# A change to a kernel

A Trainium2 kernel in raw Bass. Each change is traced through the code before it is run; then its result is given, and at the end why.

## The inputs

From the reference program:

~~~python
kernel_name = 'mk_conv_seq_d2_conv_nhwc256_r2_77eefb'
~~~

The reference program's inputs, by name, type and shape:

~~~text
x: float32 [2, 128, 128, 128]
L0_conv_n1_g: float32 [128]
L0_conv_n1_b: float32 [128]
L0_conv_n2_g: float32 [128]
L0_conv_n2_b: float32 [128]
L0_conv_w1: float32 [2, 8, 16, 16]
L0_conv_b1: float32 [2, 8, 16]
L0_conv_w2: float32 [2, 8, 16, 16]
L0_conv_b2: float32 [2, 8, 16]
L0_conv_mw1: float32 [128, 512]
L0_conv_mb1: float32 [512]
L0_conv_mw2: float32 [512, 128]
L0_conv_mb2: float32 [128]
L1_conv_n1_g: float32 [128]
L1_conv_n1_b: float32 [128]
L1_conv_n2_g: float32 [128]
L1_conv_n2_b: float32 [128]
L1_conv_w1: float32 [2, 8, 16, 16]
L1_conv_b1: float32 [2, 8, 16]
L1_conv_w2: float32 [2, 8, 16, 16]
L1_conv_b2: float32 [2, 8, 16]
L1_conv_mw1: float32 [128, 512]
L1_conv_mb1: float32 [512]
L1_conv_mw2: float32 [512, 128]
L1_conv_mb2: float32 [128]
~~~

## The kernel

This version passes the check below. Parts that the changes do not touch are left out, as marked.

~~~python
from contextlib import ExitStack
import numpy as np
import concourse.bass as bass
from concourse import mybir
F32 = mybir.dt.float32
F32R = mybir.dt.float32r
I32 = mybir.dt.int32
ALU = mybir.AluOpType
ACT = mybir.ActivationFunctionType
P = 128
IMAGES, LAYERS = 2, 2
H = W = C = 128
HALF = C // 2
BLOCK = 16
BLOCKS = HALF // BLOCK
LATENT = 4 * C
CHUNKS = LATENT // P
KWS = W // 2
ROWS = 4
TILES = H // ROWS
TOK = ROWS * W
GROUP = 4
CGROUPS = C // GROUP
BATCHES = KWS // GROUP
# ... lines 25 to 29 left out
STEPS = [(layer, image) for layer in range(LAYERS) for image in range(IMAGES)]
LAG = 2
PAIRS = TILES // 2
RS = PAIRS + LAG
BATCH = (4, 8, 8, 8, 4)
PRO_POOL = (2, 4, 4, 4, 1)
PRO_ACT = (2, 4, 4, 4, 1)
CONSTS = 7 * P + 2 * BLOCKS
# ... lines 38 to 45 stand in the diff
SPEC_IN = 16 * 4
RAW_IN = MLP_IN = 16 * 2
X_CREDIT = 2
def row_of():
    h = np.arange(P)
    h[:HALF], h[HALF] = np.arange(1, HALF + 1), 0
    return h
def dft_constants():
# ... lines 54 to 64 left out
    ih = np.concatenate([np.cos(turn * np.outer(k_of, h[:HALF + 1])),
                         np.sin(turn * np.outer(k_of, -h[HALF + 1:]))], 1) * scale
# ... lines 67 to 72 left out
    mask = (block[:, None] == np.arange(BLOCKS)[None]).astype(np.float64)
    parts = [fw.reshape(P, P), fh, ih, de.reshape(P, P).T, do.reshape(P, P).T, np.eye(P), reverse]
    return np.concatenate([*parts, mask, -mask], 1).astype(np.float32)
class Chain:
    def __init__(self, eng, sem):
        self.eng, self.sem, self.base, self.trip, self.n = eng, sem, 0, None, 0
    def add(self, ins):
        ins.then_inc(self.sem, 1)
        self.n += 1
    def settle(self):
        at = self.base + self.n
        self.eng.wait_ge(self.sem, at if self.trip is None else self.trip * self.per + at)
# ... lines 85 to 89 left out
def afno(nc, x, consts, params, out):
    ctx = ExitStack()
    with ctx:
        top = [(nc.sbuf_base + 63) // 64 * 64]
        def at(name, shape, offset, dtype=F32):
            return nc.alloc_sbuf_tensor_at(name, shape, dtype, offset=offset)
        def size(shape):
            return int(np.prod(shape[1:])) * 4
        def sb(name, shape, dtype=F32):
            offset = top[0]
            top[0] = (offset + size(shape) + 31) // 32 * 32
            return at(name, shape, offset, dtype)
        def sem(name):
            return ctx.enter_context(nc.semaphore(name))
# ... lines 104 to 108 left out
        for i in range(2):
            arena_at[i] = top[0]
            arena[i] = sb(f"arena{i}", [P, H, C])
        flat = [a[:, :, :].rearrange("p h c -> p (h c)") for a in arena]
        paired = [a.rearrange("p (t h e) -> p t h e", h=H, e=2) for a in flat]
        spectra = [a.rearrange("p (k a b d) -> p k a b d", a=2, b=2, d=HALF) for a in flat]
        columns_of = [a.rearrange("p (q c k) -> p q c k", q=2, c=HALF) for a in flat]
# ... lines 116 to 119 left out
        def y_of(s):
            return columns_of[s % 2]
        def v_of(s):
            return paired[(s + 1) % 2]
        def resid_of(s):
            return arena[s % 2]
        cst = sb("cst", [P, CONSTS])
        FW, FH, IH, DE, DO, IDENT, REVERSE = (cst[:, i * P:(i + 1) * P] for i in range(7))
        mask = cst[:, 7 * P:].rearrange("p (s b) -> p s b", s=2)
        w1s = sb("w1s", [P, 2, 2, 2, HALF])
        w2s = sb("w2s", [P, 2, 2, HALF])
        wraw = sb("wraw", [P, 2, 2, 2, BLOCK])
# ... lines 132 to 137 stand in the diff
        gain2, beta2, mb1 = columns[:, 0:1], columns[:, 1:2], columns[:, 2:]
        mb1f = sb("mb1f", [P, CHUNKS])
        stats = sb("stats", [P, 2, 4 * ROWS, 3])
        rstd = sb("rstd", [P, 2, 4 * ROWS])
        var = sb("var", [P, 4 * ROWS])
        nt0 = sb("nt0", [P, 4 * ROWS])
        xout_at = top[0]
        xout = sb("xout", [P, 2, ROWS, C])
        assert top[0] <= nc.sbuf_usable_end, (top[0], nc.sbuf_usable_end)
        mw1raw = at("mw1raw", [P, LATENT], xout_at + size([P, ROWS, C]))
        o = work_at
# ... lines 149 to 156 stand in the diff
        assert o <= work_at + EARLY * size([P, ROWS, C])
        o = work_at
        xnext = at("xnext", [P, 4, ROWS, C], o); o += size(xnext.shape)
        gz = at("gz", [P, 4, ROWS, C], o); o += size(gz.shape)
        hn = at("hn", [P, 2, ROWS, C], o); o += size(hn.shape)
        hth = at("hth", [P, 2, TOK], o, F32R); o += size(hth.shape)
        htl = at("htl", [P, 2, TOK], o, F32R); o += size(htl.shape)
        gel = at("gel", [P, 2, CHUNKS, TOK], o); o += size(gel.shape)
        mw1h = at("mw1h", [P, LATENT], o, F32R); o += size(mw1h.shape)
        mw1l = at("mw1l", [P, LATENT], o, F32R); o += size(mw1l.shape)
        mw2 = at("mw2", [P, CHUNKS, C], o); o += size(mw2.shape)
        mb2rep = at("mb2rep", [P, C], o); o += size(mb2rep.shape)
        shift = at("shift", [P, 2, 4 * ROWS], o); o += size(shift.shape)
        assert o <= work_end
        o = arena_at[1]
        pst = at("pst", [P, TILES * ROWS, 3], o); o += size(pst.shape)
        prs = at("prs", [P, TILES * ROWS], o); o += size(prs.shape)
        pnm = at("pnm", [P, TILES * ROWS], o); o += size(pnm.shape)
        pva = at("pva", [P, PB * ROWS], o); o += size(pva.shape)
        pn0 = at("pn0", [P, PB * ROWS], o); o += size(pn0.shape)
        ps = ctx.enter_context(nc.psum_tensor("ps", [P, 8, 512], F32))
        between = nc.dram_tensor("between", [IMAGES, H, W, C], F32).ap()
        aside = nc.dram_tensor("aside", [IMAGES, TILES, W, ROWS, C], F32).ap()
        cst_in, mask_in = sem("cst_in"), sem("mask_in")
        x_in = [sem(f"x_in{b}") for b in range(len(BATCH))]
        spec_in, gain_in, raw_in, mlp_in = sem("spec_in"), sem("gain_in"), sem("raw_in"), sem("mlp_in")
# ... lines 183 to 190 left out
        ih_mm, v_act, v_dve = sem("ih_mm"), sem("v_act"), sem("v_dve")
        mlp_w, mlp_b_mm, mlp_b = sem("mlp_w"), sem("mlp_b_mm"), sem("mlp_b")
        iw_mm, h2_done, rs_done = sem("iw_mm"), sem("h2_done"), sem("rs_done")
# ... lines 194 to 203 left out
        dve_own = sem("dve_own")
# ... lines 205 to 254 left out
        def _(sp):
            def load_spectral(layer):
                p = params[layer]
                sp.dma_start(wraw[:, :, :, :, :], p["blocks"]).then_inc(spec_in, 16)
                sp.dma_start(vectors[:, 0:3, :], p["vectors"]).then_inc(spec_in, 16)
                b2 = p["b2"].unsqueeze(0).to_broadcast([P, 2, 2, HALF])
                sp.dma_start(b2rep[:, :, :, :], b2).then_inc(spec_in, 16)
                sp.dma_start(betarow[0:1, :], p["n1_b"]).then_inc(spec_in, 16)
            def load_gain(layer):
                sp.dma_start(gain1[:, :], params[layer]["n1_g"].to_broadcast([P, C])).then_inc(gain_in, 16)
            def load_raw(layer):
                sp.dma_start(mw1raw[:, :], params[layer]["mw1"]).then_inc(raw_in, 16)
                sp.dma_start(columns[:, :], params[layer]["columns"]).then_inc(raw_in, 16)
            def load_mlp(layer):
                p = params[layer]
                sp.dma_start(mw2[:, :, :], p["mw2"].rearrange("(m k) c -> k m c", m=CHUNKS)).then_inc(mlp_in, 16)
                sp.dma_start(mb2rep[:, :], p["mb2"].to_broadcast([P, C])).then_inc(mlp_in, 16)
# ... lines 272 to 274 left out
            for b in range(len(BATCH)):
                lo, hi = at_row[b], at_row[b + 1]
                if lo <= HALF < hi:
                    load_first(b, lo, HALF - lo, lo + 1)
                    sp.dma_start(first[:, HALF, :], source[0][0]).then_inc(row0_in, 16)
# ... lines 280 to 295 left out
            def put_aside(s, j, r):
                sp.wait_ge(r_done, R_POOL0 + TILES * s + 4 * j + r + 1)
                to = aside[(s + 1) % 2, bass.ds(4 * j + r, 1)].rearrange("t w h c -> w (t h) c")
                sp.dma_start(to, gz[:, r]).then_inc(gz_st[r], 16)
            for s, (layer, _) in enumerate(STEPS):
# ... lines 301 to 313 left out
                if not last and STEPS[s + 1][0] != layer:
# ... lines 315 to 325 left out
                for n in range(TILES):
                    sp.wait_ge(ih_mm, CGROUPS * s + n + 1)
                    sp.dma_start(resid_of(s)[:, ROWS * n:ROWS * n + ROWS, :], aside[s % 2, n]).then_inc(
                        resid_in[min(n // 4, 2)], 16)
                if not last:
                    with sp.Fori(1, TILES // 4 - 1) as j:
                        for r in range(4):
                            store(j - 1, r)
                            load(j, r)
                            put_aside(s, j - 1, r)
                    for r in range(4):
                        store(TILES // 4 - 2, r)
                        load(TILES // 4 - 1, r)
# ... lines 339 to 344 stand in the diff
                        for r in range(4):
                            store(j, r)
                    for r in range(4):
                        store(TILES // 4 - 1, r)
            for i in range(2):
                sp.wait_ge(x_st[i], 16 * (TILES // 2) * len(STEPS))
            sp.wait_ge(row0_st, 16 * len(STEPS))
        @block.tensor
        def _(pe):
            def dc_bias(n):
                pe.wait_ge(spec_built, n + 1)
                if n:
                    pe.wait_ge(h2_done, TILES * IMAGES * n)
                for q in range(2):
                    mm = pe.matmul(ps[:, 7, q:q + 1], w1s[0:HALF, 0, q].rearrange("p r c -> p (r c)"),
                                   beta64[0:HALF, q:q + 1], start=(q == 0), stop=True, skip_group_check=True)
                mm.then_inc(dc_mm, 1)
            def evicted(s, cg):
                if s == 0:
                    pe.wait_ge(a_act, cg + 1)
                elif cg % 2:
                    pe.wait_ge(a_dve, CGROUPS // 2 * (s - 1) + cg // 2 + 1)
                else:
                    pe.wait_ge(a_act, CGROUPS + CGROUPS // 2 * (s - 1) + cg // 2 + 1)
            def dft_w(s):
                if s:
                    pe.wait_ge(z_new, TILES * s)
                else:
                    pe.wait_ge(z_dve, Z_DVE0)
                    pe.wait_ge(z_act, sum(PRO_ACT))
                    pe.wait_ge(z_pool, sum(PRO_POOL))
                for cg in range(CGROUPS):
                    if cg >= 4:
                        evicted(s, cg - 4)
                    for i in range(GROUP):
                        mm = pe.matmul(ps[:, 2 + cg % 4, P * i:P * i + P], rows_of(s)[:, (GROUP * cg + i) // 2, :, i % 2], FW,
                                       start=True, stop=True)
                    mm.then_inc(s1_mm, 1)
            def dft_h(s, n):
# ... lines 384 to 387 left out
                for i in range(GROUP):
                    mm = pe.matmul(ps[:, q, P * i:P * i + P],
                                   spec_of(s)[:, GROUP * b + i, q].rearrange("p r c -> p (r c)"), FH,
                                   start=True, stop=True)
                mm.then_inc(s2_mm, 1)
            def mix1(s, n):
# ... lines 394 to 405 left out
                if alone:
                    dst = ps[:, 2 + q, 0:P].rearrange("p (j k) -> p j k", j=1)
                    mm = both(dst, nyq[HALF:P, q].rearrange("p (j k) -> p j k", j=1), odd[HALF:P], even[HALF:P], True)
                else:
                    dst = ps[:, 2 + q].rearrange("p (j k) -> p j k", j=GROUP)
                    src = gsb[:, q]
                    if g >= 2:
                        mm = both(dst, src, even, odd, True)
                    else:
                        both(dst[:, 1:], src[:, 1:], even, odd, True)
                        both(dst[:, 0:1], src[0:HALF, 0:1], even[0:HALF], odd[0:HALF], False)
                        mm = pe.matmul(ps[:, 2 + q, 0:1], IDENT, dcbias[:, q:q + 1], start=False, stop=True,
                                       skip_group_check=True)
                mm.then_inc(m1_mm, 1)
            def mix2(s, n):
                q, kws = n % 2, 1 if n in (2, 3) else GROUP
# ... lines 422 to 424 left out
                for i in range(kws):
                    mm = pe.matmul(ps[:, 4 + q, P * i:P * i + P], osb[:, q, i, :],
                                   w2s[:, q].rearrange("p r c -> p (r c)"), start=True, stop=True)
                mm.then_inc(m2_mm, 1)
            def filter_(s):
                for cg in (CGROUPS // 2 - 2, CGROUPS // 2 - 1):
                    evicted(s, cg)
                pe.wait_ge(x_out, X_CREDIT + TILES * s)
                dft_h(s, 0)
                for cg in (CGROUPS - 2, CGROUPS - 1):
                    evicted(s, cg)
                dft_h(s, 1)
                pe.wait_ge(spec_done, 1 + s // IMAGES)
# ... lines 438 to 443 left out
                    mix2(s, n)
                    if n == 5:
                        edges(s)
            def edges(s):
                pe.wait_ge(t_edge, s + 1)
                for i, m in enumerate((REVERSE, IDENT)):
# ... lines 450 to 465 stand in the diff
                for cg in range(CGROUPS):
# ... lines 467 to 473 stand in the diff
                                       y_of(s)[:, q, ch, :], IH, start=True, stop=True)
                    mm.then_inc(ih_mm, 1)
                    if cg == SOON + 1:
                        first_pair(s, 0, SOON)
# ... lines 478 to 484 stand in the diff
                pe.wait_ge(h2_done, TILES * s + 2 * p)
                even = v_of(s)[:, :, bass.ds(p * ROWS, ROWS), :]
                odd = v_of(s)[:, :, bass.ds(p * -ROWS + (H - ROWS), ROWS), :]
                pe.matmul(ps[:, 6], DE, even, start=True, stop=True)
                if isinstance(p, int) and p == PAIRS - 1:
                    dst = ps[:, 7].rearrange("p (t h e) -> p t h e", h=ROWS, e=2)
                    pe.matmul(dst[:, :, 1:], DO, odd[:, :, 1:], start=True, stop=True, skip_group_check=True)
                    mm = pe.matmul(dst[:, :, 0], DE, odd[:, :, 0], start=False, stop=True, skip_group_check=True)
                else:
                    mm = pe.matmul(ps[:, 7], DO, odd, start=True, stop=True)
                mm.then_inc(iw_mm, 1)
            def turn(s, n, r):
# ... lines 497 to 499 left out
                for i in range(ROWS):
                    mm = pe.transpose(ps[:, 4 + r % 2, P * i:P * i + P], hn[:, r % 2, i, :], IDENT)
                mm.then_inc(t_mm, 1)
            def fc1(s, n, r, m):
                if m == 0:
                    pe.wait_ge(lo_out, TILES * s + n + 1)
                if not (isinstance(n, int) and n == 0 and m < 2):
                    pe.wait_ge(gelu_out, CHUNKS * TILES * s + CHUNKS * n + m - 1)
                h, l = mw1h[:, P * m:P * m + P], mw1l[:, P * m:P * m + P]
                bank = ps[:, 2 + m % 2]
                pe.matmul(bank, h, hth[:, r % 2, :], start=True, stop=False)
                pe.matmul(bank, h, htl[:, r % 2, :], start=False, stop=False)
                pe.matmul(bank, l, hth[:, r % 2, :], start=False, stop=True).then_inc(f1_mm, 1)
            def fc2(s, n, r, m):
                pe.wait_ge(gelu_out, CHUNKS * TILES * s + CHUNKS * n + m + 1)
                if m == 0:
                    pe.wait_ge(x_out, X_CREDIT + TILES * s + n - 1)
                for i in range(ROWS):
                    mm = pe.matmul(ps[:, r % 2, P * i:P * i + P], gel[:, r % 2, m, P * i:P * i + P], mw2[:, m, :],
# ... lines 519 to 529 stand in the diff
                    if m == 1:
                        pe.wait_ge(mlp_b, s + 1)
                        turn(s, 1, 1)
                pe.wait_ge(mlp_in, MLP_IN * (s + 1))
                def tile(j, r):
                    n = 4 * j + r
                    known = n if isinstance(j, int) else 4
                    for m in range(CHUNKS):
# ... lines 538 to 542 left out
                        if m == 1 and known + 2 < TILES:
                            turn(s, n + 2, r + 2)
                with pe.Fori(0, TILES // 4 - 2) as j:
                    for r in range(4):
                        tile(j, r)
                for n in range(TILES - 8, TILES):
# ... lines 549 to 557 stand in the diff
        @block.scalar
        def _(act):
            def a_out(s, q, j, r):
                act.wait_ge(s1_mm, CGROUPS * s + CGROUPS // 2 * q + 4 * j + r + 1)
                evict_a(act.copy, s, q, 4 * j + r, r).then_inc(a_act, 1)
            def g_copy(s, n, q, first=False):
                act.wait_ge(s2_mm, 2 * BATCHES * s + spectrum_of(n) + 1)
                if first:
                    act.copy(nyq[HALF:P, q], ps[HALF:P, q, 0:P])
                else:
                    act.wait_ge(m1_mm, UNITS * s + n - 1)
                act.copy(gsb[:, q].rearrange("p j k -> p (j k)"), ps[:, q]).then_inc(g_out, 1)
            def e_copy(s, n, q, kws=GROUP):
                act.wait_ge(m1_mm, UNITS * s + n + 1)
                src = ps[:, 2 + q].rearrange("p (j k) -> p j k", j=GROUP)
                act.copy(usb[:, q, 0:kws, 0:EVEN], src[:, 0:kws, 0:EVEN]).then_inc(e_out, 1)
            def o_relu(s, n, q, kws=GROUP, first=False):
# ... lines 575 to 577 left out
                dst = osb[:, q, 0:kws, :].rearrange("p j k -> p (j k)")
                src = usb[:, q, 0:kws, :].rearrange("p j k -> p (j k)")
                act.activation(dst, src, ACT.Relu, bias=b1v[:, q:q + 1]).then_inc(o_out, 1)
            def v_out_(s, cg, r):
                act.wait_ge(ih_mm, CGROUPS * s + cg + 1)
                evict_v(act.copy, s, cg, r).then_inc(v_act, 1)
            def normal(s, j, r, part):
# ... lines 585 to 589 left out
                for i in (2 * part, 2 * part + 1):
                    row = resid_of(s)[:, bass.ds(ROWS * n + i, 1), :].rearrange("p h c -> p (h c)")
                    ins = act.activation(hn[:, r % 2, i, :], row, ACT.Identity,
                                         bias=shift[:, r // 2, r % 2 * ROWS + i:r % 2 * ROWS + i + 1],
                                         scale=rstd[:, r // 2, r % 2 * ROWS + i:r % 2 * ROWS + i + 1])
                if part:
                    ins.then_inc(hn_done, 1)
            def hi(s, n, r):
                act.wait_ge(t_mm, TILES * s + n + 1)
                act.copy(hth[:, r % 2, :], ps[:, 4 + r % 2]).then_inc(hi_out, 1)
            def gelu(s, n, r, m):
                act.wait_ge(f1_mm, CHUNKS * TILES * s + CHUNKS * n + m + 1)
                if m == 0 and not (isinstance(n, int) and n < 2):
                    act.wait_ge(f2_mm, TILES * s + n - 1)
                act.activation(gel[:, r % 2, m, :], ps[:, 2 + m % 2], ACT.Gelu, bias=mb1f[:, m:m + 1]).then_inc(
                    gelu_out, 1)
            act.dma_start(cst[:, CONSTS - 2 * BLOCKS:], consts[:, CONSTS - 2 * BLOCKS:]).then_inc(mask_in, 16)
            act.dma_start(cst[:, :CONSTS - 2 * BLOCKS], consts[:, :CONSTS - 2 * BLOCKS]).then_inc(cst_in, 16)
            for b in range(len(BATCH)):
                act.wait_ge(st_pro, b + 1)
                for t in range(sum(BATCH[:b + 1]) - PRO_ACT[b], sum(BATCH[:b + 1])):
                    for i in range(ROWS):
                        h = t * ROWS + i
                        ins = act.activation(zrow(0, h), pairs(first[:, h, :]), ACT.Identity,
                                             bias=pnm[:, h:h + 1], scale=prs[:, h:h + 1])
                    ins.then_inc(z_act, 1)
            for s in range(len(STEPS)):
# ... lines 617 to 634 left out
                for q in range(2):
                    e_copy(s, 2 + q, q, kws=1)
                    o_relu(s, 2 + q, q, kws=1)
# ... lines 638 to 643 left out
                    o_relu(s, n, 0)
                    if not last:
                        g_copy(s, n + 2, 0)
                    e_copy(s, n + 1, 1)
                    o_relu(s, n + 1, 1)
                with act.Fori(1, BATCHES - 1) as b:
# ... lines 650 to 658 stand in the diff
                    if n == 0:
                        hi(s, 0, 0)
                act.wait_ge(mlp_b, s + 1)
                for m in range(CHUNKS):
                    if m == 2:
                        hi(s, 1, 1)
                    gelu(s, 0, 0, m)
                def tile(j, r):
                    n = 4 * j + r
                    known = n if isinstance(j, int) else 4
                    for m in range(CHUNKS):
# ... lines 670 to 680 left out
                with act.Fori(1, TILES // 4 - 1) as j:
                    for r in range(4):
                        tile(j, r)
                for r in range(4):
                    tile(TILES // 4 - 1, r)
        @block.vector
        def _(dve):
# ... lines 688 to 706 stand in the diff
                dve.wait_ge(dc_mm, n + 1)
                own.add(dve.tensor_scalar(dcbias[:, :], ps[:, 7, 0:2], DC, None, ALU.mult))
                own.add(dve.tensor_scalar(betarow[0:1, :], betarow[0:1, :], DC, None, ALU.mult))
                for q in range(2):
                    for kind in range(2):
                        t = w1s[:, kind, q].rearrange("p r c -> p (r c)")
                        own.add(dve.tensor_scalar(t, t, gain64[:, q:q + 1], None, ALU.mult))
                own.settle()
                dve.nop().then_inc(spec_done, 1)
            def bn(buf, row, to):
                for i in range(ROWS - 2, -1, -2):
                    src = buf[:, bass.ds(row + i, 2), :].rearrange("p h c -> p c h")
                    ins = dve.bn_stats(to[:, i:i + 2, :].rearrange("p h k -> p (h k)"), src)
                return ins
            dve.wait_ge(mask_in, 16)
            dve.nop().then_inc(x_out, X_CREDIT)
            for b in range(len(BATCH)):
# ... lines 724 to 734 left out
                dve.scalar_tensor_tensor(pnm[:, own_rows], pst[:, own_rows, 1], -1.0, prs[:, own_rows],
                                         ALU.mult, ALU.mult).then_inc(st_pro, 1)
# ... lines 737 to 740 left out
                for t in range(t0 + PRO_POOL[b], t0 + BATCH[b] - PRO_ACT[b]):
                    for i in range(ROWS):
                        h = ROWS * t + i
                        ins = dve.tensor_scalar(zrow(0, h), pairs(first[:, h, :]), pst[:, h, 1:2], prs[:, h:h + 1],
                                                ALU.subtract, ALU.mult)
                    ins.then_inc(z_dve, 1)
            def a_out(s, q, j, r):
                dve.wait_ge(s1_mm, CGROUPS * s + CGROUPS // 2 * q + 4 * j + r + 1)
                evict_a(dve.tensor_copy, s, q, 4 * j + r, r).then_inc(a_dve, 1)
            def residual(t):
                if t == R_POOL0:
                    dve.wait_ge(gain_in, 16)
                    own.add(dve.tensor_copy(ps[:, 7, C:2 * C], gain1[:, :]))
# ... lines 754 to 756 left out
                    own.settle()
# ... lines 758 to 760 left out
                tmp = ps[:, 6].rearrange("p (h c) -> p h c", h=ROWS)
                own.add(dve.tensor_tensor(by_row(tmp), ztile(0, ROWS * t), gains(ps[:, 7, C:2 * C]), ALU.mult))
                own.settle()
                dve.tensor_tensor(first[:, h, :], first[:, h, :], tmp, ALU.add).then_inc(r_dve, 1)
            def combine(s, n, q, kws=GROUP):
                dve.wait_ge(e_out, UNITS * s + n + 1)
                odd = ps[:, 2 + q].rearrange("p (j k) -> p j k", j=GROUP)[:, 0:kws, EVEN:]
                u = usb[:, q, 0:kws, :]
                ops = (ALU.add, ALU.subtract) if kws > 1 else (ALU.subtract, ALU.add)
                dve.tensor_tensor(u[:, :, EVEN:], u[:, :, 1:KWS], odd, ops[1])
                ins = dve.tensor_tensor(u[:, :, 1:KWS], u[:, :, 1:KWS], odd, ops[0])
# ... lines 772 to 797 stand in the diff
                own.settle()
                shift = yedge[0:1, 0, 0].rearrange("p c q -> p q c")
                own.add(dve.tensor_tensor(shift, shift, betarow[0:1, :].rearrange("p (q c) -> p q c", q=2), ALU.add))
                own.settle()
                for i, op in enumerate((ALU.add, ALU.subtract)):
                    ins = dve.tensor_tensor(tedge[:, i], yedge[:, :, 0].rearrange("p k c q -> p k (c q)"),
                                            yedge[:, :, 1].rearrange("p k c q -> p k (c q)"), op)
                ins.then_inc(t_edge, 1)
            def edges_out(s):
                dve.wait_ge(x_mm, s + 1)
                dst = y_of(s)[:, :, :, 0:2].rearrange("p q c r -> p r q c")
                src = ps[:, 6, 0:2 * C].rearrange("p (r c q) -> p r q c", r=2, q=2)
                for r in range(2):
                    ins = dve.tensor_scalar(dst[:, r], src[:, r], 0.5, None, ALU.mult)
                ins.then_inc(y_done, 1)
            def v_out_(s, cg, r):
                dve.wait_ge(ih_mm, CGROUPS * s + cg + 1)
                evict_v(dve.tensor_copy, s, cg, r).then_inc(v_dve, 1)
            def split_weights(s):
                dve.wait_ge(raw_in, RAW_IN * (s + 1))
                own.add(dve.tensor_scalar(mw1h[:, :], mw1raw[:, :], gain2[:, 0:1], None, ALU.mult))
                own.settle()
                dve.scalar_tensor_tensor(mw1l[:, :], mw1raw[:, :], gain2[:, 0:1], mw1h[:, :].bitcast(F32),
# ... lines 821 to 844 stand in the diff
                top, low = (by_row(resid_of(s)[:, bass.ds(ROWS * (4 * i + 2 * h + e), ROWS), :]) for e in range(2))
                even = ps[:, 6].rearrange("p (t h e) -> p h t e", h=ROWS, e=2)
                odd = ps[:, 7].rearrange("p (t h e) -> p h t e", h=ROWS, e=2)
                own.add(dve.tensor_tensor(top, even, top, ALU.add))
                if last:
                    dve.tensor_tensor(low[:, 0:1], odd[:, 0:1], low[:, 0:1], ALU.add)
                    own.add(dve.tensor_tensor(low[:, 1:], even[:, 2::-1], low[:, 1:], ALU.add))
                    own.settle()
                    dve.tensor_tensor(top[:, 0:3], odd[:, :0:-1], top[:, 0:3], ALU.add)
                    ins = dve.tensor_tensor(low[:, 1:], low[:, 1:], odd[:, 1:], ALU.subtract)
                else:
                    own.add(dve.tensor_tensor(low, even[:, ::-1], low, ALU.add))
                    own.settle()
                    dve.tensor_tensor(top, odd[:, ::-1], top, ALU.add)
                    ins = dve.tensor_tensor(low, low, odd, ALU.subtract)
                ins.then_inc(h2_done, 2)
            def lower(s, n, r):
                dve.wait_ge(hi_out, TILES * s + n + 1)
                dve.tensor_tensor(htl[:, r % 2, :], ps[:, 4 + r % 2], hth[:, r % 2, :].bitcast(F32),
                                  ALU.subtract).then_inc(lo_out, 1)
            def x_new(s, i, r):
# ... lines 866 to 874 left out
                dve.tensor_tensor(xout[:, r % 2].rearrange("p h c -> p (h c)"), ps[:, r % 2], t, ALU.add).then_inc(
                    x_out, 1)
            def last_tile(s):
# ... lines 878 to 880 left out
                t = resid_of(s)[:, ROWS * (TILES - 1):, :].rearrange("p h c -> p (h c)")
                dve.tensor_tensor(xout[:, 1].rearrange("p h c -> p (h c)"), ps[:, 1], t, ALU.add).then_inc(x_out, 1)
            for s in range(len(STEPS)):
                last = s == len(STEPS) - 1
                if s:
                    dve.wait_ge(x_out, X_CREDIT + TILES * s)
# ... lines 887 to 897 stand in the diff
                combine(s, 2, 0, kws=1)
                shrink(s, 1, 0, 1)
                combine(s, 3, 1, kws=1)
                shrink(s, 2, BATCHES, 0, kws=1)
                combine(s, 4, 0)
                shrink(s, 3, BATCHES, 1, kws=1)
# ... lines 904 to 911 left out
                with dve.Fori(2, BATCHES - 1) as b:
                    own.enter(b, 2, 2)
                    batch(b)
                own.leave(BATCHES - 1)
                batch(BATCHES - 1, last=True)
                dve.wait_ge(y_done, (UNITS + 1) * (s + 1))
                with dve.Fori(0, SOON // 4) as j:
                    for r in (1, 3):
                        v_out_(s, 4 * j + r, r)
                split_weights(s)
# ... lines 922 to 934 stand in the diff
                    main = known < PAIRS
                    nxt = not last and known >= LAG
                    if main:
                        if known >= 2:
                            dve.wait_ge(hn_done, TILES * s + 2 * q - 2)
                        if known:
# ... lines 941 to 948 stand in the diff
                        x_new(s, i + (2 * h - 5) // 4, (2 * h - 5) % 4)
                    if main:
                        dve.wait_ge(h2_done, TILES * s + 2 * q + 2)
                        for e in range(2):
                            ins = bn(resid_of(s), (4 * i + 2 * h + e) * ROWS, stats[:, h, e * ROWS:(e + 1) * ROWS, :])
                    if nxt and known >= 4:
                        dve.wait_ge(z_new, TILES * s + 2 * q - 6)
                    if nxt:
                        for e in range(2):
# ... lines 958 to 961 left out
                            ins = bn(xnext[:, 2 * h + e], 0, stats[:, h, rows_, :])
                    if main or nxt:
                        own.add(ins)
                        own.settle()
                        a, b = 0 if main else 2 * ROWS, 4 * ROWS if nxt else 2 * ROWS
                        inverse_std(dve, own, stats[:, h, a:b, 2], var[:, a:b], rstd[:, h, a:b], nt0[:, a:b])
                        dve.scalar_tensor_tensor(shift[:, h, a:b], stats[:, h, a:b, 1], -1.0, rstd[:, h, a:b],
                                                 ALU.mult, ALU.mult).then_inc(rs_done, 1)
# ... lines 970 to 980 left out
                pair(1, 1)
                dve.wait_ge(resid_in[2], RESID_IN[2] * (s + 1))
                with dve.Fori(2, PAIRS // 2 - 1) as i:
                    own.enter(i, 2 * 14, 2)
                    for h in range(2):
                        pair(i, h)
# ... lines 987 to 995 stand in the diff
            def scale(s, h0, tmp):
                pool.tensor_tensor(by_row(tmp), ztile(s, h0), gains(gain1[:, :]), ALU.mult).then_inc(gz_done, 1)
            def residual(to, xtile, tmp):
                pool.tensor_tensor(to, xtile, tmp, ALU.add).then_inc(r_done, 1)
            for b in range(len(BATCH)):
                pool.wait_ge(st_pro, b + 1)
                for t in range(sum(BATCH[:b]), sum(BATCH[:b]) + PRO_POOL[b]):
                    for i in range(ROWS):
                        h = t * ROWS + i
                        ins = pool.tensor_scalar(zrow(0, h), pairs(first[:, h, :]), prs[:, h:h + 1], pnm[:, h:h + 1],
                                                 ALU.mult, ALU.add)
                    ins.then_inc(z_pool, 1)
# ... lines 1008 to 1018 left out
            for s in range(len(STEPS)):
# ... lines 1020 to 1023 left out
                def z_rows(j, r):
                    h0 = ROWS * tile_of(j, r)
                    for k in range(ROWS):
                        row = (2 + r % 2) * ROWS + k
                        ins = pool.tensor_scalar(zrow(s + 1, h0 + k), pairs(xnext[:, r, k, :]), rstd[:, r // 2, row:row + 1],
                                                 shift[:, r // 2, row:row + 1], ALU.mult, ALU.add)
                    ins.then_inc(z_new, 1)
                def bias(s, j, r):
                    t = resid_of(s)[:, bass.ds(ROWS * (4 * j + r), ROWS), :]
                    b = mb2rep[:, :].unsqueeze(1).to_broadcast([P, ROWS, C])
                    pool.tensor_tensor(t, t, b, ALU.add).then_inc(mb2_done, 1)
# ... lines 1035 to 1112 left out
~~~

## The check

Each version is built for the chip and then run in the instruction-level simulator with its race detector on. The run must end, and the outputs must be finite and agree with the reference within bounds. A version can fail by a data race, a semaphore race, a deadlock, NaN or inf, wrong values, a read of memory that it has not written, or a refusal by the build. The simulator fills memory that was never written with NaN and refuses most reads of bytes that still belong to an earlier tile. The race detector takes semaphore waits and drains, with what follows from them, as order. Queue order serves between TensorE's matmuls and transposes, except in the row-tile case below; on another engine it does not order a compute instruction's write after an earlier compute instruction's read, whatever the distance. It also counts as data races, when nothing orders them, two engines on one PSUM bank and 32-partition quadrant, reads included; two matmuls from different row tiles of one tiling mode into one bank and quadrant; and two Pool instructions in which different Q7 cores both read or both write the same 16 partitions, the cores being counted from each operand's start partition. A wait on an engine's compute instruction covers its earlier compute instructions. Most reads of SBUF or PSUM bytes last written under another tensor's name are refused, padding included.

## Change 1, to the kernel above

~~~diff
--- before.py
+++ after.py
@@ -38,8 +38,11 @@
 EVEN = KWS + 1
 PB = 8
 R_DVE = 20
+PARTS = 12
 EARLY = 13
 SOON = 24
+V_DVE = SOON // 2 + 2
+V_ACT = CGROUPS - V_DVE
 R_POOL0 = TILES - R_DVE
 ROW0_BATCH = 2
 Z_DVE0 = TILES - sum(PRO_ACT) - sum(PRO_POOL)
@@ -132,6 +135,7 @@
         vectors = sb("vectors", [P, 4, 2])
         gain64, beta64, b1v, dcbias = (vectors[:, i, :] for i in range(4))
         b2rep = sb("b2rep", [P, 2, 2, HALF])
+        b2cols = sb("b2cols", [P, 2, HALF, 2])
         betarow = sb("betarow", [P, C])
         gain1 = sb("gain1", [P, C])
         columns = sb("columns", [P, 2 + CHUNKS])
@@ -149,8 +153,8 @@
         gsb = at("gsb", [P, 2, GROUP, P], o); o += size(gsb.shape)
         usb = at("usb", [P, 2, GROUP, P], o); o += size(usb.shape)
         osb = at("osb", [P, 2, GROUP, P], o); o += size(osb.shape)
-        vsb = at("vsb", [P, 2, GROUP, 2, HALF], o); o += size(vsb.shape)
-        csb = at("csb", [P, 2, GROUP, 2, HALF], o); o += size(csb.shape)
+        vsb = at("vsb", [P, 2, HALF, GROUP, 2], o); o += size(vsb.shape)
+        csb = at("csb", [P, 2, HALF, GROUP, 2], o); o += size(csb.shape)
         nyq = at("nyq", [P, 2, P], o); o += size(nyq.shape)
         yedge = at("yedge", [P, 2, 2, HALF, 2], o); o += size(yedge.shape)
         tedge = at("tedge", [P, 2, 2, C], o); o += size(tedge.shape)
@@ -339,6 +343,7 @@
                         put_aside(s, TILES // 4 - 2, r)
                     for r in range(4):
                         store(TILES // 4 - 1, r)
+                    for r in range(4):
                         put_aside(s, TILES // 4 - 1, r)
                 else:
                     with sp.Fori(0, TILES // 4 - 1) as j:
@@ -450,16 +455,22 @@
                     mm = pe.matmul(ps[:, 6, 0:2 * C], m, tedge[:, i].rearrange("p k c -> p (k c)"),
                                    start=(i == 0), stop=(i == 1))
                 mm.then_inc(x_mm, 1)
+            def turned(s, cg):
+                if cg > SOON + 3:
+                    pe.wait_ge(v_act, V_ACT * s + cg // 2 + 1 + (cg - SOON - 3) // 2)
+                elif cg % 2:
+                    pe.wait_ge(v_dve, V_DVE * s + cg // 2 + 1)
+                else:
+                    pe.wait_ge(v_act, V_ACT * s + cg // 2 + 1)
             def first_pair(s, a, b):
                 if a == 0:
                     pe.wait_ge(h2_done, TILES * s)
-                for v in (v_act, v_dve):
-                    pe.wait_ge(v, CGROUPS // 2 * s + b // 2)
+                for cg in (b - 2, b - 1):
+                    turned(s, cg)
                 t = slice(GROUP // 2 * a, GROUP // 2 * b)
                 for bank, m, h0 in ((6, DE, 0), (7, DO, H - ROWS)):
-                    dst = ps[:, bank, ROWS * GROUP * a:ROWS * GROUP * b]
-                    mm = pe.matmul(dst, m, v_of(s)[:, t, h0:h0 + ROWS, :], start=(a == 0), stop=True,
-                                   skip_group_check=True)
+                    dst = ps[:, bank - (2 if a else 0), 0:ROWS * GROUP * (b - a)]
+                    mm = pe.matmul(dst, m, v_of(s)[:, t, h0:h0 + ROWS, :], start=True, stop=True)
                 mm.then_inc(iw_soon if a == 0 else iw_mm, 1)
             def idft_h(s):
                 pe.wait_ge(y_done, (UNITS + 1) * (s + 1) - 1)
@@ -467,7 +478,7 @@
                     if cg == CGROUPS // 2:
                         pe.wait_ge(y_done, (UNITS + 1) * (s + 1))
                     if cg >= 4:
-                        pe.wait_ge(v_dve if cg % 2 else v_act, CGROUPS // 2 * s + (cg - 4) // 2 + 1)
+                        turned(s, cg - 4)
                     for i in range(GROUP):
                         ch, q = place(GROUP * cg + i)
                         mm = pe.matmul(ps[:, cg % 4, P * i:P * i + P],
@@ -478,7 +489,7 @@
             def mlp_bias(s):
                 pe.wait_ge(raw_in, RAW_IN * (s + 1))
                 for m in range(CHUNKS):
-                    mm = pe.matmul(ps[:, 5, m:m + 1], mw1raw[:, P * m:P * m + P], beta2[:, 0:1],
+                    mm = pe.matmul(ps[:, 0, m:m + 1], mw1raw[:, P * m:P * m + P], beta2[:, 0:1],
                                    start=(m == 0), stop=(m == CHUNKS - 1), skip_group_check=True)
                 mm.then_inc(mlp_b_mm, 1)
             def idft_w(s, p):
@@ -519,11 +530,17 @@
                                    start=(m == 0 and i == 0), stop=(m == CHUNKS - 1), skip_group_check=True)
                 if m == CHUNKS - 1:
                     mm.then_inc(f2_mm, 1)
+            def keep_warm(n):
+                for _ in range(n):
+                    pe.matmul(ps[:, 2, 0:P], IDENT, FH, start=True, stop=True)
             def mlp(s):
+                turned(s, SOON + 3)
                 first_pair(s, SOON, CGROUPS)
                 mlp_bias(s)
                 idft_w(s, 1)
+                keep_warm(14)
                 turn(s, 0, 0)
+                keep_warm(5)
                 pe.wait_ge(mlp_w, s + 1)
                 for m in range(CHUNKS):
                     fc1(s, 0, 0, m)
@@ -549,9 +566,11 @@
                     tile(n // 4, n % 4)
             pe.wait_ge(cst_in, 16)
             for s in range(len(STEPS)):
-                if s % IMAGES == 0:
+                if s == 0:
+                    dc_bias(0)
+                dft_w(s)
+                if s and s % IMAGES == 0:
                     dc_bias(s // IMAGES)
-                dft_w(s)
                 filter_(s)
                 idft_h(s)
                 mlp(s)
@@ -650,9 +669,11 @@
                     batch(b)
                 batch(BATCHES - 1, last=True)
                 act.wait_ge(y_done, (UNITS + 1) * (s + 1))
-                with act.Fori(0, CGROUPS // 4) as j:
+                with act.Fori(0, SOON // 4) as j:
                     for r in (0, 2):
                         v_out_(s, 4 * j + r, r)
+                for cg in (SOON, SOON + 2, *range(SOON + 4, CGROUPS)):
+                    v_out_(s, cg, cg % 4)
                 for n in range(2):
                     for part in range(2):
                         normal(s, 0, n, part)
@@ -688,19 +709,23 @@
             own = Chain(dve, dve_own)
             def build_spectral(n):
                 dve.wait_ge(spec_in, SPEC_IN * (n + 1))
-                if n:
-                    dve.wait_ge(ih_mm, CGROUPS * n * IMAGES)
+                for part in range(PARTS):
+                    build_part(part)
+                build_done()
+            def build_part(part):
+                dst, raw = ((w1s[:, 0], wraw[:, 0]), (w1s[:, 1], wraw[:, 0]), (w2s[:, :], wraw[:, 1]))[part // 4]
                 re, im = slice(0, HALF), slice(HALF, P)
-                jobs = [(w1s[:, 0], wraw[:, 0], [(re, 0, 0, 0), (re, 1, 1, 0), (im, 0, 1, 1), (im, 1, 0, 0)]),
-                        (w1s[:, 1], wraw[:, 0], [(re, 0, 1, 0), (re, 1, 0, 1), (im, 0, 0, 0), (im, 1, 1, 0)]),
-                        (w2s[:, :], wraw[:, 1], [(re, 0, 0, 0), (re, 1, 1, 0), (im, 0, 1, 1), (im, 1, 0, 0)])]
-                for dst, raw, parts in jobs:
-                    for part, col, j, sign in parts:
-                        for q in range(2):
-                            src = raw[part, j, q, :].unsqueeze(1).to_broadcast([HALF, BLOCKS, BLOCK])
-                            m = mask[part, sign, :].unsqueeze(2).to_broadcast([HALF, BLOCKS, BLOCK])
-                            to = dst[part, q, col, :].rearrange("p (b o) -> p b o", b=BLOCKS)
-                            own.add(dve.tensor_tensor(to, src, m, ALU.mult))
+                half, col, j, sign = (
+                    ((re, 0, 0, 0), (re, 1, 1, 0), (im, 0, 1, 1), (im, 1, 0, 0)),
+                    ((re, 0, 1, 0), (re, 1, 0, 1), (im, 0, 0, 0), (im, 1, 1, 0)),
+                    ((re, 0, 0, 0), (re, 1, 1, 0), (im, 0, 1, 1), (im, 1, 0, 0)))[part // 4][part % 4]
+                for q in range(2):
+                    src = raw[half, j, q, :].unsqueeze(1).to_broadcast([HALF, BLOCKS, BLOCK])
+                    m = mask[half, sign, :].unsqueeze(2).to_broadcast([HALF, BLOCKS, BLOCK])
+                    to = dst[half, q, col, :].rearrange("p (b o) -> p b o", b=BLOCKS)
+                    own.add(dve.tensor_tensor(to, src, m, ALU.mult))
+            def build_done():
+                own.add(dve.tensor_copy(b2cols[:, :, :, :], b2rep[:, :, :, :].rearrange("p q r c -> p q c r")))
                 own.settle()
                 dve.nop().then_inc(spec_built, 1)
             def scale_spectral(n):
@@ -772,26 +797,24 @@
                 ins.then_inc(u_out, 1)
             def shrink(s, n, b, q, kws=GROUP):
                 dve.wait_ge(m2_mm, UNITS * s + n + 1)
-                bias = b2rep[:, q].rearrange("p r c -> p (r c)").unsqueeze(1).to_broadcast([P, kws, P])
-                v = vsb[:, q].rearrange("p j r c -> p j (r c)")[:, 0:kws]
-                cl = csb[:, q].rearrange("p j r c -> p j (r c)")[:, 0:kws]
-                src = ps[:, 4 + q, 0:P * kws].rearrange("p (j k) -> p j k", j=kws)
+                bias = b2cols[:, q].unsqueeze(2).to_broadcast([P, HALF, kws, 2])
+                v, cl = vsb[:, q, :, 0:kws], csb[:, q, :, 0:kws]
+                src = ps[:, 4 + q, 0:P * kws].rearrange("p (j r c) -> p c j r", j=kws, r=2)
                 dve.tensor_tensor(v, src, bias, ALU.add).then_inc(v_out, 1)
                 dve.wait_ge(v_out, UNITS * s + n + 1)
                 own.add(dve.tensor_scalar(cl, v, -LAM, LAM, ALU.max, ALU.min))
                 own.settle()
-                v, cl = vsb[:, q], csb[:, q]
                 if kws == 1 or isinstance(b, int) and b == 0:
-                    edge = yedge[:, 0 if kws > 1 else 1, :, :, q]
-                    ins = dve.tensor_tensor(edge, v[:, 0], cl[:, 0], ALU.subtract)
+                    edge = yedge[:, 0 if kws > 1 else 1, :, :, q].rearrange("p r c -> p c r")
+                    ins = dve.tensor_tensor(edge, v[:, :, 0], cl[:, :, 0], ALU.subtract)
                     if kws == 1:
                         ins.then_inc(y_done, 1)
                         return
                     own.add(ins)
-                    dst, v, cl = y_of(s)[:, q, :, 2:2 * GROUP], v[:, 1:], cl[:, 1:]
+                    dst, v, cl = y_of(s)[:, q, :, 2:2 * GROUP], v[:, :, 1:], cl[:, :, 1:]
                 else:
                     dst = y_of(s)[:, q, :, bass.ds(2 * GROUP * b, 2 * GROUP)]
-                v, cl = (t.rearrange("p j r c -> p c (j r)") for t in (v, cl))
+                v, cl = (t.rearrange("p c j r -> p c (j r)") for t in (v, cl))
                 dve.tensor_tensor(dst, v, cl, ALU.subtract).then_inc(y_done, 1)
             def edges(s):
                 dve.wait_ge(y_done, (UNITS + 1) * s + 4)
@@ -821,24 +844,21 @@
                                          ALU.mult, ALU.subtract).then_inc(mlp_w, 1)
             def shift_bias(s):
                 dve.wait_ge(mlp_b_mm, s + 1)
-                dve.tensor_tensor(mb1f[:, :], ps[:, 5, 0:CHUNKS], mb1[:, :], ALU.add).then_inc(mlp_b, 1)
-            def h2_soon(s, a, b):
+                dve.tensor_tensor(mb1f[:, :], ps[:, 0, 0:CHUNKS], mb1[:, :], ALU.add).then_inc(mlp_b, 1)
+            def first_sums(s, a, b):
                 t = slice(GROUP // 2 * a, GROUP // 2 * b)
                 top, low = (by_row(resid_of(s)[:, ROWS * e:ROWS * e + ROWS, :])[:, :, t] for e in range(2))
-                even = ps[:, 6].rearrange("p (t h e) -> p h t e", h=ROWS, e=2)[:, :, t]
-                odd = ps[:, 7].rearrange("p (t h e) -> p h t e", h=ROWS, e=2)[:, :, t]
+                even, odd = (ps[:, bank - (2 if a else 0), 0:ROWS * GROUP * (b - a)].rearrange(
+                    "p (t h e) -> p h t e", h=ROWS, e=2) for bank in (6, 7))
+                return top, low, even, odd
+            def h2_evens(s, a, b):
+                top, low, even, _ = first_sums(s, a, b)
                 own.add(dve.tensor_tensor(top, even, top, ALU.add))
-                yield
                 own.add(dve.tensor_tensor(low, even[:, ::-1], low, ALU.add))
-                yield
-                own.settle()
+            def h2_odds(s, a, b):
+                top, low, _, odd = first_sums(s, a, b)
                 own.add(dve.tensor_tensor(top, odd[:, ::-1], top, ALU.add))
-                ins = dve.tensor_tensor(low, low, odd, ALU.subtract)
-                if b == CGROUPS:
-                    ins.then_inc(h2_done, 2)
-                else:
-                    own.add(ins)
-                yield
+                own.add(dve.tensor_tensor(low, low, odd, ALU.subtract))
             def h2(s, i, h):
                 dve.wait_ge(iw_mm, PAIRS * s + 2 * i + h + 1)
                 last = isinstance(i, int) and 2 * i + h == PAIRS - 1
@@ -887,11 +907,20 @@
                 if s == 0:
                     for t in range(R_POOL0, TILES):
                         residual(t)
-                else:
+                elif s % IMAGES:
                     for q in range(2):
                         with dve.Fori(0, CGROUPS // 8) as j:
                             for r in (1, 3):
                                 a_out(s, q, j, r)
+                else:
+                    dve.wait_ge(spec_in, SPEC_IN * (s // IMAGES + 1))
+                    for cg in range(1, CGROUPS, 2):
+                        a_out(s, 2 * cg // CGROUPS, cg % (CGROUPS // 2) // 4, cg % 4)
+                        if cg // 2 < PARTS:
+                            build_part(cg // 2)
+                        if cg // 2 == PARTS:
+                            build_done()
+                    scale_spectral(s // IMAGES)
                 combine(s, 0, 0)
                 combine(s, 1, 1)
                 shrink(s, 0, 0, 0)
@@ -922,13 +951,11 @@
                 dve.wait_ge(resid_in[0], RESID_IN[0] * (s + 1))
                 v_out_(s, SOON + 1, 1)
                 dve.wait_ge(iw_soon, s + 1)
-                sums = h2_soon(s, 0, SOON)
-                next(sums)
+                h2_evens(s, 0, SOON)
                 v_out_(s, SOON + 3, 3)
-                next(sums)
-                v_out_(s, SOON + 5, 1)
-                next(sums)
-                v_out_(s, SOON + 7, 3)
+                own.settle()
+                h2_odds(s, 0, SOON)
+                own.settle()
                 def pair(i, h):
                     q = 2 * i + h
                     known = q if isinstance(i, int) else 4
@@ -941,8 +968,11 @@
                             h2(s, i, h)
                         else:
                             dve.wait_ge(iw_mm, PAIRS * s + 1)
-                            for _ in h2_soon(s, SOON, CGROUPS):
-                                pass
+                            h2_evens(s, SOON, CGROUPS)
+                            own.settle()
+                            h2_odds(s, SOON, CGROUPS)
+                            own.settle()
+                            dve.nop().then_inc(h2_done, 2)
                     if 1 <= known <= PAIRS:
                         lower(s, 2 * q - 2, (2 * h - 2) % 4)
                     if 3 <= known <= PAIRS or last and known > PAIRS:
@@ -987,9 +1017,6 @@
                 own.leave(PAIRS // 2 - 1)
                 for q in range(PAIRS - 2, PAIRS + LAG):
                     pair(q // 2, q % 2)
-                if s + 1 < len(STEPS) and STEPS[s + 1][0] != STEPS[s][0]:
-                    build_spectral(STEPS[s + 1][0])
-                    scale_spectral(STEPS[s + 1][0])
                 last_tile(s)
         @block.gpsimd
         def _(pool):
~~~

### Trace

1. The hunks in order.
   - Constants PARTS=12, V_DVE=24//2+2=14, V_ACT=32-14=18.
   - New SBUF tensor `b2cols`. `vsb` and `csb` become [P,2,HALF,GROUP,2].
   - SP: the last four `put_aside` calls move behind the four stores.
   - PE: `turned` replaces the v_act/v_dve counts. The second part of `first_pair` moves to banks 4 and 5, `mlp_bias` moves to bank 0, `keep_warm` writes bank 2, and `dc_bias(1)` goes behind `dft_w(2)`.
   - ACT: the eviction loop covers 24 groups, then six static ones.
   - DVE: the build is split into parts inside the evictions of step 2, `shrink` gets a new layout, `shift_bias` reads bank 0, `h2_soon` becomes evens/odds, and the build at the end of step 1 goes away.

2. Space. `b2cols` is 2·64·2·4 = 1024 bytes. Visible tensors after the arenas: cst 3616, w1s 2048, w2s 1024, wraw 512, vectors 32, b2rep 1024, b2cols 1024, betarow 512, gain1 512, columns 32, mb1f 32, stats 384, rstd 128, var 64, nt0 64, xout 4096. The sum is 15104. The arenas take 131072. The work region is not printed; if it holds the 128 rows of `first` it is 65536. The total is then 211712 against the usable ≈208 KiB (212992) that the Trainium skill gives in "SBUF — State Buffer". That leaves 1280 bytes, less the unseen base. It fits on these numbers, with a remainder of doubt. The early region is 5·4096+1024+2048+2048 = 25600 ≤ 13·2048 = 26624.

3. SP order. Can `store(7, r)` wait on something that needs `put_aside(s, 7, r)`? The stores wait on x_out, up to tile 31. The gz slots for tiles 28 to 31 need the asides of 24 to 27, which are issued earlier as `put_aside(s, TILES // 4 - 2, r)`. The late asides only free slots for the next step, where osb and vsb overlay gz. The wait guarding that overlay is in lines left out, and the gz_st counts per r do not change. No cycle appears.

4. Eviction counts. ACT: `Fori(0, 6)` with r in (0,2) gives 12 increments (0 to 22), then 24, 26, 28, 29, 30, 31 give 13 to 18. `turned`: cg 24 gives 13 and 26 gives 14. cg 28 gives 15+(28-27)//2=15, 29 gives 15+1=16, 30 gives 16+1=17, 31 gives 16+2=18. All match the order. DVE: 12 from the loop, then 25 and 27, so 14; cg 27 waits 27//2+1=14. The per-step bases 18s and 14s agree.

5. Is there a deadlock around SOON? PE issues cg 25 and then `first_pair(s, 0, 24)`, waiting v_act 12 and v_dve 12. DVE evicts 25, waits iw_soon, does the evens, then evicts 27, which needs ih_mm 28. PE reaches cg 27 with `turned` of 23. cg 29 needs 25, which DVE did before iw_soon. cg 31 needs 27. Everything advances. ACT's 28 to 31 need only ih_mm.

6. `first_pair(s, 24, 32)`. It reads columns from cg 24 to 31. `turned(s, SOON + 3)` gives v_dve 14s+14 and cg 31 gives v_act 18s+18, so both engines' writes are covered. Shape: t is 48:64, 16·4·2 = 128 columns, and dst is 0:16·8 = 128. The first part has 48·8 = 384. `first_sums` rearranges the same widths with t=16 and t=48.

7. Banks 4 and 5. Their last users in the step are mix2 and shrink; PE waited y_done for the whole filter. The DVE reads are settled before `dve.nop().then_inc(h2_done, 2)`, so the nop's increment comes behind real completions. `turn(s, 0, 0)` writes bank 4; its own wait is in lines left out, but its input hn needs rstd, which DVE makes after h2_done. `idft_w(s, 1)` reuses 6 and 7 after h2_done TILES·s+2, and the first-part reads there are settled earlier.

8. `keep_warm` on bank 2. The previous reader is ACT's eviction of cg 30; v_act 18s+18 was waited before. The next writer is fc1 with m=0 on PE itself, with start=True, and gelu reads only after f1_mm. Can another engine be in bank 2 during the 14 or the 5 matmuls? None of the printed DVE or ACT instructions is: lower and hi use 4 and 5, h2 uses 6 and 7. IDENT and FH are constants loaded under cst_in.

9. `mlp_bias` in bank 0. cg 28 was the last idft_h use, evicted by ACT under count 15. `shift_bias` waits mlp_b_mm and reads the same bank. fc2 of tile 0 writes bank 0; PE has passed `pe.wait_ge(mlp_b, s + 1)` at m==1 by then. Both ends are ordered.

10. Step 2 on DVE. For cg 1, 3, …, 31: q = 2cg//32 is 0 up to 15 and 1 from 17, j = cg%16//4, r = cg%4. These reproduce the old arguments. Parts 0 to 11 go with cg 1 to 23 and `build_done` with cg 25. PE in `dft_w(2)` needs evictions, then `dc_bias(1)` waits spec_built 2 and h2_done 64, both reached. DVE then waits dc_mm 2 in `scale_spectral`. PE takes spec_done 2 in `filter_` later, after dft_h(s,0) and (s,1), which need evictions and x_out at X_CREDIT + TILES * s, a count that DVE has itself waited for before its evictions. No circle.

11. Hazards of the moved build. w1s and w2s were last read by mix1/mix2 of step 1. DVE waits `x_out, X_CREDIT + TILES * s`, and its earlier waits on later PE matmuls cover those reads. The removed ih_mm wait is thus not missed. `dcbias` is rewritten after dc_mm, behind all mix1 reads. betarow is scaled after edges(1). The SP guards for the layer-1 loads are left out; the consumers move later, except that of b2rep, which `build_done` now reads ahead of the shrinks, behind the spec_in wait. dc_bias writes bank 7, whose last reader is covered by h2_done 64; dft_w uses 2 to 5.

12. `b2cols`. It is written in `build_done` and followed by `own.settle()` before any shrink. Its rewrite at s=2 follows reads in step 1, each followed by `dve.wait_ge(v_out, ...)`. First use: `build_spectral(0)` also ends in `build_done`.

13. `shrink` layout. bias is [P,64,kws,2], v is the same, and src is "p c j r" with c=64. Partition plus three dims is no more than the 4-D layout. The edge is rearranged to [P,64,2] and v[:, :, 0] is [P,64,2]. For b=0, v[:, :, 1:] gives 3·2 = 6 against dst 2:8. For others it is 8 against 8. (j r) has strides 2 and 1 and merges. The index 2j+r is as before. In PSUM only one operand is read and none is written.

14. Own chain. The new adds in step 2 stand in unrolled Python outside any Fori, and pair(0, 0) is outside `own.enter`, so the per-trip numbers 2·14 and 2 are unchanged. In `h2_evens`/`h2_odds` the read of `low` and `top` follows a settle.

15. Weighing. No certain fault appears. The riskiest new access is the second `first_pair` into banks 4 and 5 beside the DVE and the later turns; the settle before the h2_done nop closes it. Remaining doubt: the SBUF total near the limit, and left-out lines that might hold old v_act counts. The forecast is a pass.

Verdict before the run: it passes the check (chance of passing: 83 in 100).

### Result

The version passed the check. It also gave the right result on a Trainium2 chip.

## Why change 1 passed

A near version failed with a data race:

~~~text
PsumBankConflict: PSUM bank conflict (core 0): PE WRITE(ps) and the earlier DVE READ(ps) both use PSUM bank 7, partitions 0-31, and nothing orders them: the earlier instruction is DVE instruction #401 and engine PE is only synchronized with DVE instructions through #399.
Prior Instruction I-10429 : DVE TensorTensor out=[dt.float32@arena0_50_set+512:[[16384, 128], [128, 4], [1, 96]]] in=[dt.float32@arena0_50_set+512:[[16384, 128], [128, 4], [1, 96]], dt.float32@ps_set+3584:[[4096, 128], [2, 4], [8, 48], [1, 2]]] op=AluOpType.subtract  update:S[dve_own]++1
[cut]
~~~

From that version to this one:

~~~diff
--- before.py
+++ after.py
@@ -470,7 +470,6 @@
                 t = slice(GROUP // 2 * a, GROUP // 2 * b)
                 for bank, m, h0 in ((6, DE, 0), (7, DO, H - ROWS)):
-                    dst = ps[:, bank, ROWS * GROUP * a:ROWS * GROUP * b]
-                    mm = pe.matmul(dst, m, v_of(s)[:, t, h0:h0 + ROWS, :], start=(a == 0), stop=True,
-                                   skip_group_check=True)
+                    dst = ps[:, bank - (2 if a else 0), 0:ROWS * GROUP * (b - a)]
+                    mm = pe.matmul(dst, m, v_of(s)[:, t, h0:h0 + ROWS, :], start=True, stop=True)
                 mm.then_inc(iw_soon if a == 0 else iw_mm, 1)
             def idft_h(s):
@@ -491,5 +490,5 @@
                 pe.wait_ge(raw_in, RAW_IN * (s + 1))
                 for m in range(CHUNKS):
-                    mm = pe.matmul(ps[:, 5, m:m + 1], mw1raw[:, P * m:P * m + P], beta2[:, 0:1],
+                    mm = pe.matmul(ps[:, 0, m:m + 1], mw1raw[:, P * m:P * m + P], beta2[:, 0:1],
                                    start=(m == 0), stop=(m == CHUNKS - 1), skip_group_check=True)
                 mm.then_inc(mlp_b_mm, 1)
@@ -846,10 +845,10 @@
             def shift_bias(s):
                 dve.wait_ge(mlp_b_mm, s + 1)
-                dve.tensor_tensor(mb1f[:, :], ps[:, 5, 0:CHUNKS], mb1[:, :], ALU.add).then_inc(mlp_b, 1)
+                dve.tensor_tensor(mb1f[:, :], ps[:, 0, 0:CHUNKS], mb1[:, :], ALU.add).then_inc(mlp_b, 1)
             def first_sums(s, a, b):
                 t = slice(GROUP // 2 * a, GROUP // 2 * b)
                 top, low = (by_row(resid_of(s)[:, ROWS * e:ROWS * e + ROWS, :])[:, :, t] for e in range(2))
-                even = ps[:, 6].rearrange("p (t h e) -> p h t e", h=ROWS, e=2)[:, :, t]
-                odd = ps[:, 7].rearrange("p (t h e) -> p h t e", h=ROWS, e=2)[:, :, t]
+                even, odd = (ps[:, bank - (2 if a else 0), 0:ROWS * GROUP * (b - a)].rearrange(
+                    "p (t h e) -> p h t e", h=ROWS, e=2) for bank in (6, 7))
                 return top, low, even, odd
             def h2_evens(s, a, b):
~~~

It could most easily have broken at `first_pair(s, SOON, CGROUPS)`. PE waits there for v_act 18s+18 and, through `turned(s, SOON + 3)`, v_dve 14s+14. DVE issues that last eviction, `v_out_(s, SOON + 3, 3)`, before `h2_odds(s, 0, SOON)`. The waits therefore order nothing against the odd sums, which still read bank 7.

`dst = ps[:, bank - (2 if a else 0), ...]` keeps this right: the second part goes to banks 4 and 5. The near version kept `ps[:, bank, ...]`. Its message names a PE write against DVE #401, a subtract over `ps_set+3584` (7·512, bank 7) with 48 pairs. That is `low, low, odd` of the first part. PE was ordered only through #399. The PE instruction is not named, but the other PE writes to bank 7 that follow these sums, in `idft_w`, `dc_bias` and the next step's first `first_pair`, all wait for an h2_done count that comes behind the settled sums. That leaves the second `first_pair`, whose bank the diff changes.

The rule, in the check and on the PSUM page, counts the bank and quadrant, so disjoint columns do not help.

The old kernel also used bank 7, but there `v_out_(s, SOON + 7, 3)` followed the odd sums, and the v_dve wait covered them. That eviction is now ACT's.

`mlp_bias` moved to bank 0 because bank 5 now holds second-part odd sums; v_act 18s+18 covers bank 0's last eviction. Banks 6 and 7 are reused by `idft_w(s, 1)` only after h2_done 32s+2, whose nop follows both settles.

The trace in hindsight. The forecast was right. Steps 6, 7 and 9 decided it: the widths of 384 and 128 columns, the earlier users of banks 4 and 5, the settled reads before `idft_w(s, 1)`, and bank 0. The trace never asked what sharing banks 6 and 7 would have done, which the near version's run answers. The eviction counts 14 and 18 and the visible SBUF sum of 15104 recount correctly. Step 2 guessed the work region at 65536 bytes; steps 3, 7, 11 and 14 leaned on left-out lines for the overlay guard, the wait in `turn`, the layer-1 load guards and the place of `pair(0, 0)`. The pass settles the doubts about space and about old v_act counts in unseen lines, for this build and check.

To carry over. When evictions move between engines or ahead of other PSUM reads, check which reads the consumer's semaphore wait still covers, per bank and quadrant rather than per column.
